# A change to a kernel

A Trainium2 kernel in raw Bass. Each change is traced through the code before it is run; then its result is given, and at the end why.

## The inputs

From the reference program:

~~~python
kernel_name = 'mk_prb_d2_jaxref_r8_f5b2c4'
~~~

The reference program's inputs, by name, type and shape:

~~~text
L0_attn_x: float32 [16, 256, 128]
L0_attn_Wq: float32 [128, 128]
L0_attn_Wk: float32 [128, 128]
L0_attn_Wv: float32 [128, 128]
L0_attn_Wo: float32 [128, 128]
L0_ffn_Wg: float32 [128, 8]
L0_ffn_bg: float32 [8]
L0_ffn_W1: float32 [8, 128, 512]
L0_ffn_b1: float32 [8, 512]
L0_ffn_W2: float32 [8, 512, 128]
L0_ffn_b2: float32 [8, 128]
L1_attn_w_qkv: float32 [128, 384]
L1_attn_w_proj: float32 [128, 128]
L1_attn_b_proj: float32 [128]
L1_ffn_W_r: float32 [128, 128]
L1_ffn_W_k: float32 [128, 128]
L1_ffn_W_v: float32 [128, 128]
L1_ffn_mu_r: float32 [128]
L1_ffn_mu_k: float32 [128]
~~~

## The kernel

This version passes the check below. Parts that the changes do not touch are left out, as marked.

~~~python
import functools
from contextlib import ExitStack
import numpy as np
import concourse.bass as bass
from concourse import mybir
P = 128
D = 128
H, DH = 16, 8
B, T = 16, 256
TOK = B * T
NT = TOK // P
GT = 4
NG = NT // GT
NE, HID, TOPK = 8, 512, 2
NC = HID // P
NS = TOK * TOPK // P + NE - 1
EPS_LN, EPS_DEN, EPS_GATE = 1e-5, 1e-6, 1e-8
BIG = 3.0e38
BIASP, NBIAS = NE * D, NE * D + D
CONSTS = {}
_at = 0
for _name, _n in (("ident", P), ("head_mask", P + H), ("cos", 2 * DH), ("sin", 2 * DH), ("first", NE),
# ... lines 23 to 26 left out
NCONST, NKEPT = _at, CONSTS["ones"][0]
# ... lines 28 to 30 left out
    def put(name, a):
        lo, hi = CONSTS[name]
        c[:, lo:hi] = a
# ... lines 34 to 52 left out
def build(nc, x_in, Wq, Wk, Wv, Wo, Wg, bg, W1, b1, W2, b2, w_qkv, w_proj, b_proj, W_r, W_k, W_v,
          mu_r, mu_k, consts, out):
    f32, f32r, bf16, i32 = mybir.dt.float32, mybir.dt.float32r, mybir.dt.bfloat16, mybir.dt.int32
    ALU, ACT, AX = mybir.AluOpType, mybir.ActivationFunctionType, mybir.AxisListType
    ds = bass.ds
    st = ExitStack()
    def sbuf(name, shape, dt=f32):
        return st.enter_context(nc.sbuf_tensor(name, shape, dt))
    def sem(name):
        return st.enter_context(nc.semaphore(name))
    xn_dram = nc.dram_tensor("xn_rows", (TOK, D), f32, kind="Internal").ap()
    y_dram = nc.dram_tensor("expert_rows", (NS * P, D), f32, kind="Internal").ap()
    cst = sbuf("cst", [P, NKEPT])
    def const(name):
        lo, hi = CONSTS[name]
        return cst[:, lo:hi]
    def passing(name):
        lo, hi = CONSTS[name]
        return cq[:, lo - NKEPT:hi - NKEPT]
    ident = const("ident")
    x_sb = sbuf("x_sb", [P, NT, D])
    NB = 4
    xn = [sbuf(f"xn{p}", [P, GT, D]) for p in range(NB)]
    xT = [sbuf(f"xT{p}", [P, GT, P]) for p in range(2)]
    NQ = 3 * D + NE
    DA = D + H
    NW = 2 * D + DA
# ... lines 80 to 82 left out
    NX = 4
    w1 = [sbuf(f"w1_{n}", [P, HID]) for n in range(NX)]
    b1T = sbuf("b1T", [P, NE * NC])
    w2_sb = sbuf("w2_sb", [P, NE * NC, D])
# ... lines 87 to 96 left out
    bias3 = sbuf("bias3", [P, NBIAS], bf16)
    ones_bf = sbuf("ones_bf", [P, P], bf16)
# ... lines 99 to 131 left out
    slot_exp = sbuf("slot_exp", [1, NS], i32)
    slot_at = sbuf("slot_at", [1, NS], i32)
    slot_tok = sbuf("slot_tok", [P, NS], i32)
    AHEAD = 6
    xg = [sbuf(f"xg{n}", [P, D]) for n in range(NX)]
    ye = [sbuf(f"ye{n}", [P, D]) for n in range(NX)]
    xgT = [sbuf(f"xgT{n}", [P, P]) for n in range(2)]
    hidT = xT
    E9 = DH + 1
    HED = H * E9 * DH
# ... lines 142 to 144 left out
    def kept(r, p):
        return 2 if r else p
# ... lines 147 to 153 left out
    def routing(b, lo, n):
        return b[:, lo * NT * NE:(lo + n) * NT * NE]
# ... lines 156 to 167 left out
    def row(n):
        return r32[:, n, :]
    y_tok, yT0 = sbuf("y_tok", [P, 2 * D])[:, :], sbuf("yT0", [P, 2 * P])[:, :]
    ps_all = st.enter_context(nc.psum_tensor("banks", [P, 8 * 512], f32))
    ps = [ps_all[:, n * 512:(n + 1) * 512] for n in range(8)]
# ... lines 173 to 176 left out
    bias_in, bias_split, bias_rows = sem("bias_in"), sem("bias_split"), sem("bias_rows")
# ... lines 178 to 194 left out
    w2_in = sem("w2_in")
    xgT_ps, xgT_ready, up_ps, gelu_ready = sem("xgT_ps"), sem("xgT_ready"), sem("up_ps"), sem("gelu_ready")
    down_ps, ye_ready = sem("down_ps"), sem("ye_ready")
# ... lines 198 to 205 left out
    ITS = NG // 2
    def from_(g, n):
        return not isinstance(g, int) or g >= n
    def till(g, n):
        return not isinstance(g, int) or g <= n
    def moments(v, layer, g, n):
        for k in range(GT):
            last = nc.vector.bn_stats(stats[n][:, k, :], x_sb[:, ds(g * GT + k, 1), :])
        last.then_inc(ln_stats[layer], 1)
        v.wait_ge(ln_stats[layer], g + 1)
        for k in range(GT):
            last = nc.vector.bn_aggr(mv[n][:, k, :], stats[n][:, k, :])
        last.then_inc(ln_mv[layer], 1)
    def deviation(pool, layer, g, n):
        pool.wait_ge(ln_mv[layer], g + 1)
        nc.gpsimd.tensor_tensor(ve[n][:, :], mv[n][:, :, 1], eps4[:, :], ALU.add).then_inc(ve_ready[layer], 1)
        pool.wait_ge(ve_ready[layer], g + 1)
        nc.gpsimd.tensor_tensor(rstd[n][:, :], ve[n][:, :], mhalf[:, :], ALU.pow).then_inc(rstd_part[layer], 1)
        pool.wait_ge(rstd_part[layer], g + 1)
        nc.gpsimd.tensor_tensor(minus[n][:, :], mv[n][:, :, 0], rstd[n][:, :], ALU.mult).then_inc(shift_part[layer], 1)
        pool.wait_ge(shift_part[layer], g + 1)
        nc.gpsimd.tensor_tensor(shift[n][:, :], zero4[:, :], minus[n][:, :], ALU.subtract).then_inc(rstd_ready[layer], 1)
# ... lines 228 to 241 left out
    def keep_warm(n, bank=2):
        for _ in range(n):
            nc.tensor.matmul(ps[bank], zeros_bf[:, :], zeros_bf[:, :].unsqueeze(1).broadcast_to([P, 4, P]),
                             start=True, stop=True)
    def xT_tensor(pe, g, p):
        pe.wait_ge(xn_ready[0], g + 1)
        if from_(g, 2):
            pe.wait_ge(xT_ready, g - 1)
        for k in range(GT):
            last = nc.tensor.transpose(ps[p][:, k * P:(k + 1) * P], xn[g % NB][:, k, :], ident)
        last.then_inc(xT_ps, 1)
    NV = NQ - 2 * D
    def values1_tensor(pe, g, p):
        pe.wait_ge(xT_ready, g + 1)
        for h in range(2):
            if g:
                pe.wait_ge(v_raw, g * 2 + h - 1)
            for t in range(2):
                last = nc.tensor.matmul(ps[6 + h][:, t * NV:(t + 1) * NV], xT[p][:, 2 * h + t, :], w_in[:, 2 * D:NQ],
                                        start=True, stop=True)
            last.then_inc(v_ps, 1)
    def queries1_tensor(pe, g, h, p):
        if g:
            pe.wait_ge(rope_ready, g * 2 + h - 1)
        for t in range(2):
            last = nc.tensor.matmul(ps[4 + h][:, t * 2 * D:(t + 1) * 2 * D], xT[p][:, 2 * h + t, :], w_in[:, 0:2 * D],
                                    start=True, stop=True)
        last.then_inc(qk_ps, 1)
    def xT_scalar(act, g, p):
        act.wait_ge(xT_ps, g + 1)
        if from_(g, 2):
            act.wait_ge(qk_ps, (g - 1) * 2)
        nc.scalar.copy(xT[p][:, :, :].rearrange("p a b -> p (a b)"), ps[p]).then_inc(xT_ready, 1)
    def values1_scalar(act, g, h):
        act.wait_ge(v_ps, g * 2 + h + 1)
        nc.scalar.copy(qkv3[:, ds(g * GT + 2 * h, 2), 2 * D:NQ],
                       ps[6 + h][:, 0:2 * NV].rearrange("p (t c) -> p t c", t=2)).then_inc(v_raw, 1)
    def by_position(name):
        return const(name).rearrange("p (t d) -> p t d", d=DH).unsqueeze(2).broadcast_to([P, 2, 2 * H, DH])
    def rope_products(v, g, h):
        v.wait_ge(qk_ps, g * 2 + h + 1)
        raw = ps[4 + h].rearrange("p (t h d) -> p t h d", t=2, d=DH)
        for name, a in (("cos", qkv3), ("sin", qk_exp)):
            last = nc.vector.tensor_tensor(a[:, ds(g * GT + 2 * h, 2), 0:2 * D].rearrange("p t (h d) -> p t h d", d=DH),
                                           raw, by_position(name), ALU.mult)
        last.then_inc(rope_ready, 1)
    def split_biases(pool):
        pool.wait_ge(bias_in, 16 * 5)
        nc.gpsimd.tensor_copy(bias_part[:, 0, :], bias_sp[:, :]).then_inc(bias_split, 1)
        pool.wait_ge(bias_split, 1)
        nc.gpsimd.tensor_tensor(bias_rest[:, 0, :], bias_sp[:, :], bias_part[:, 0, :], ALU.subtract).then_inc(bias_split, 1)
        pool.wait_ge(bias_split, 2)
        nc.gpsimd.tensor_copy(bias_part[:, 1, :], bias_rest[:, 0, :]).then_inc(bias_split, 1)
        pool.wait_ge(bias_split, 3)
        nc.gpsimd.tensor_tensor(bias_rest[:, 1, :], bias_rest[:, 0, :], bias_part[:, 1, :], ALU.subtract).then_inc(bias_split, 1)
        pool.wait_ge(bias_split, 4)
        nc.gpsimd.tensor_copy(bias_part[:, 2, :], bias_rest[:, 1, :]).then_inc(bias_split, 1)
    def rope_terms(g, f):
        half = DH // 2
        q = qkv3[:, ds(g * GT, GT), 0:2 * D].rearrange("p t (h d) -> p t h d", d=DH)
        e = qk_exp[:, ds(g * GT, GT), :].rearrange("p t (h d) -> p t h d", d=DH)
        return q[:, :, :, f * half:(f + 1) * half], e[:, :, :, (1 - f) * half:(2 - f) * half]
    def rope_sum(pool, g):
        pool.wait_ge(rope_ready, g * 2 + 2)
        for f in range(2):
            a, b = rope_terms(g, f)
            last = nc.gpsimd.tensor_tensor(a, a, b, ALU.add)
        last.then_inc(rot_ready, 1)
    BY_VECTOR = (NG - 2, NG - 1)
    def rope_sum_vector(v, g, f):
        v.wait_ge(rope_ready, g * 2 + 2)
        a, b = rope_terms(g, f)
        nc.vector.tensor_tensor(a, a, b, ALU.add).then_inc(rot_last, 1)
    def exp_relu(act, g):
        if g in BY_VECTOR:
            act.wait_ge(rot_last, 2 * BY_VECTOR.index(g) + 2)
        else:
            act.wait_ge(rot_ready, g + 1)
        nc.scalar.activation(qk_exp[:, ds(g * GT, GT), :], qkv3[:, ds(g * GT, GT), 0:2 * D], ACT.Exp).then_inc(exp_part, 1)
        if g < NG - 1:
            relu(act, g)
    def relu(act, g):
        act.wait_ge(exp_part, g + 1)
        q = qkv3[:, ds(g * GT, GT), 0:2 * D]
        nc.scalar.activation(q, q, ACT.Relu).then_inc(phi_parts, 1)
    CHUNKS = ((0, NT),)
    NBLOCK = NT + NG
    BLOCKS = NBLOCK * NE
    by_group = ps[3][:, 0:BLOCKS].rearrange("p (g c) -> p g c", g=NG)
    tile_ranks, totals = by_group[:, :, 0:GT * NE], by_group[:, :, GT * NE:]
    def rank_tensor(pe, c):
# ... lines 333 to 335 left out
        if c == 0:
            pe.wait_ge(bias_zero, 1)
            nc.tensor.matmul(o, ones_bf[32:64, :], bias3[32:64, 0:BLOCKS], start=True, stop=False,
                             skip_group_check=True)
        for i in range(lo, hi):
            behind_it = i + i // GT + 1
            nc.tensor.matmul(o[:, behind_it * NE:], ones_bf[:, :],
                             m_bf[:, i, :].unsqueeze(1).broadcast_to([P, NBLOCK - behind_it, NE]),
                             start=False, stop=False, skip_group_check=True)
        nc.tensor.matmul(tile_ranks[:, lo // GT:hi // GT, :], tri_bf[:, :],
                         m_bf[:, lo:hi, :].rearrange("p (g i) e -> p g (i e)", i=GT),
                         start=False, stop=False, skip_group_check=True).then_inc(rank_ps, 1)
    def starts_tensor(pe):
        pe.wait_ge(starts_ready, 1)
        nc.tensor.matmul(ps[3][:, 0:BLOCKS], ones_bf[:, :], starts[:, :].unsqueeze(1).broadcast_to([P, NBLOCK, NE]),
                         start=False, stop=True, skip_group_check=True).then_inc(places_ps, 1)
    def turns_tensor(pe):
        pe.wait_ge(turn_key, 1)
        pe.wait_ge(v_raw, NG * 2)
        nc.tensor.matmul(ps[6][:, 0:NSP], ones_r[:, :].bitcast(f32), by_turn[:, 0, :], start=True, stop=True
                         ).then_inc(turn_keys, 1)
        keep_warm(6)
        pe.wait_ge(turn_ready, 1)
        pe.wait_ge(w_late_ready, 1)
        nc.tensor.matmul(ps[7][:, 0:NSP], row_mat[:, :], turn_hot[:, :], start=True, stop=True).then_inc(slots_ps, 1)
        nc.tensor.matmul(ps[1][0:1, 0:NSP], expert_bf[:, :], turn_hot[:, :], start=True, stop=True).then_inc(exp_ps, 1)
    READY_AT = (20, 25)
    SUMS_AT = tuple(1 + i * 33 // 16 + 2 * sum(i > n for n in READY_AT) for i in range(NT + 2))
    def gather(pool, j):
        n = j % NX
        if j >= NX:
            pool.wait_ge(xgT_ps, j - NX + 1)
        pool.indirect_dma_start(out=xg[n][:, :], out_offset=None, in_=xn_dram,
                                in_offset=bass.IndirectOffsetOnAxis(ap=slot_tok[:, j:j + 1], axis=0)
                                ).then_inc(xg_in[n], 16)
    def slots_till(g):
        return min((g + 1) * GT * TOPK + NE - 1, NS)
    def gather_y(pool, g, n):
        k, i = n // GT, g * GT + n % GT
        if n == 0:
            for m in range(NX):
                pool.wait_ge(ye_out[m], 16 * len(range(m, slots_till(g), NX)))
            pool.wait_ge(phi_ready, 2 * (g + 1))
        pool.indirect_dma_start(out=y_moe[:, i, k, :], out_offset=None, in_=y_dram,
                                in_offset=bass.IndirectOffsetOnAxis(ap=ranki[:, 0, k, i:i + 1], axis=0)
                                ).then_inc(y_in[g], 16)
    Y_SHARED, Y_LAST, Y_BEHIND = 5 * N8, 12, 4
    Y_AT = ([slots_till(0) + 2 + q * 6 // 5 for q in range(Y_SHARED)]
            + [NS - AHEAD + q // 2 for q in range(Y_LAST)])
    def gathers_y(pool, lo, n):
        for q in range(lo, min(lo + n, NG * N8)):
            gather_y(pool, q // N8, q % N8)
    def store(sp, base, s, at):
        j, n = slot(base, s), s % NX
        sp.wait_ge(ye_ready, j + 1)
        sp.dma_start(y_dram.rearrange("(s r) d -> s r d", r=P)[ds(at, 1), :, :].rearrange("a r d -> r (a d)"), ye[n][:, :]
                     ).then_inc(ye_out[n], 16)
    def slot(base, s):
        return base + s
    def load_w1(sp, base, s, e):
        j, n = slot(base, s), s % NX
        if from_(j, NX):
            sp.wait_ge(up_ps, j - NX + 1)
        sp.dma_start(w1[n][:, :], W1[ds(e, 1), :, :].rearrange("a f h -> f (a h)")).then_inc(w1_in[n], 16)
    def xg_transpose(pe, base, s):
        j, n = slot(base, s), s % NX
        pe.wait_ge(xg_in[n], (base // NX + s // NX + 1) * 16)
        if from_(j, 1):
            pe.wait_ge(xgT_ready, j)
        batches = sum(at + 2 < j for at in Y_STEP)
        if batches:
            pe.wait_ge(yT_ready, batches)
        nc.tensor.transpose(ps[6][:, 0:P], xg[n][:, :], ident).then_inc(xgT_ps, 1)
    def up(pe, base, s):
        j, p, n = slot(base, s), s % 2, s % NX
        pe.wait_ge(w1_in[n], (base // NX + s // NX + 1) * 16)
        pe.wait_ge(xgT_ready, j + 1)
        if from_(j, 2):
            pe.wait_ge(gelu_ready, j - 1)
        for c in range(NC):
            last = nc.tensor.matmul(ps[3 + p][:, c * P:(c + 1) * P], w1[n][:, c * P:(c + 1) * P], xgT[p][:, :],
                                    start=True, stop=True)
        last.then_inc(up_ps, 1)
    def down(pe, base, s, e):
        j, p = slot(base, s), s % 2
        pe.wait_ge(gelu_ready, j + 1)
        if from_(j, 1):
            pe.wait_ge(ye_ready, j)
        else:
            pe.wait_ge(w2_in, 16 * NE)
            pe.wait_ge(bias_rows, 16 * 6)
        y = ps[7][:, 0:D]
        nc.tensor.matmul(y, ones_bf[:, :], bias3[:, ds(e * D, D)], start=True, stop=False)
        for c in range(NC):
            last = nc.tensor.matmul(y, hidT[p][:, c, :], w2_sb[:, ds(e * NC + c, 1), :],
                                    start=False, stop=(c == NC - 1))
        last.then_inc(down_ps, 1)
    def xgT_copy(act, base, s):
        j, p = slot(base, s), s % 2
        act.wait_ge(xgT_ps, j + 1)
        if from_(j, 2):
            act.wait_ge(up_ps, j - 1)
        nc.scalar.copy(xgT[p][:, :], ps[6][:, 0:P]).then_inc(xgT_ready, 1)
    def gelu(act, base, s, e):
        j, p = slot(base, s), s % 2
        act.wait_ge(up_ps, j + 1)
        if from_(j, 2):
            act.wait_ge(down_ps, j - 1)
        for c in range(NC):
            last = nc.scalar.activation(hidT[p][:, c, :], ps[3 + p][:, c * P:(c + 1) * P], ACT.Gelu_apprx_tanh,
                                        bias=b1T[:, ds(e * NC + c, 1)])
        last.then_inc(gelu_ready, 1)
    def out_copy(act, base, s):
        j, n = slot(base, s), s % NX
        act.wait_ge(down_ps, j + 1)
        if from_(j, NX):
            act.wait_ge(ye_out[n], (base // NX + s // NX) * 16)
        nc.scalar.copy(ye[n][:, :], ps[7][:, 0:D]).then_inc(ye_ready, 1)
    def some(base, s):
        return not isinstance(base, int) or 0 <= base + s < NS
    def expert_tensor(pe, base, s, expert, between=None, batch=None):
        if base + s == -1:
            up(pe, base, s + 1)
        if some(base, s + 2):
            xg_transpose(pe, base, s + 2)
        if batch is not None:
            attn_transpose(pe, batch)
        if some(base, s + 1) and base + s != -1:
            up(pe, base, s + 1)
        e = expert(base + s) if some(base, s) else None
        if between:
            between()
        if some(base, s):
            down(pe, base, s, e)
    def expert_scalar(act, base, s, expert, between=None, batch=None):
        if batch is not None:
            act.wait_ge(yT_ps, batch + 1)
        if some(base, s + 2):
            xgT_copy(act, base, s + 2)
        if batch is not None:
            attn_yT(act, batch)
        if some(base, s + 1):
            gelu(act, base, s + 1, expert(base + (s + 1)))
        if between:
            between()
        if some(base, s):
            out_copy(act, base, s)
    def phi(v, b, p):
        v.wait_ge(phi_parts, b // 2 + 1)
        nc.vector.scalar_tensor_tensor(out=phib[p][:, :, :], in0=qk_exp[:, ds(b * 2, 2), :], scalar=1.0,
                                       in1=qkv3[:, ds(b * 2, 2), 0:2 * D], op0=ALU.min, op1=ALU.add).then_inc(phi_ready, 1)
    def outer_of(r):
        return outer[r].rearrange("p (h e d) -> p h e d", e=E9, d=DH)
    def attn_keys(act, b, r, p):
        act.wait_ge(phi_ready, b + 1)
        if b >= 1:
            act.wait_ge(high_ready, b * 2 - 1 + r)
            act.wait_ge(low_ready, b * 2 - 1 + r)
        nc.scalar.copy(outer_of(r)[:, :, DH, :], phib[p][:, r, D:2 * D].rearrange("p (h d) -> p h d", d=DH)
                       ).then_inc(den_ready, 1)
    def attn_outer(v, b, r, p):
        k = phib[p][:, r, D:2 * D].rearrange("p (h d) -> p h d", d=DH)
        vv = qkv3[:, ds(b * 2 + r, 1), 2 * D:3 * D].rearrange("p a (e h) -> p h (a e)", h=H)
        if from_(b, 1):
            v.wait_ge(high_ready, b * 2 - 1 + r)
            v.wait_ge(low_ready, b * 2 - 1 + r)
        if r == 0:
            v.wait_ge(phi_ready, b + 1)
        nc.vector.tensor_tensor(outer_of(r)[:, :, 0:DH, :],
                                k.unsqueeze(2).broadcast_to([P, H, DH, DH]),
                                vv.unsqueeze(3).broadcast_to([P, H, DH, DH]), ALU.mult).then_inc(outer_ready, 1)
    def attn_high(act, b, r, p):
        i = b * 2 + r
        act.wait_ge(outer_ready, i + 1)
        act.wait_ge(den_ready, i + 1)
        if from_(b, 2 - r):
            act.wait_ge(cum_ps, b * 2 - (0 if r else 2))
        nc.scalar.copy(high[kept(r, p)], outer[r]).then_inc(high_ready, 1)
    def attn_low(v, b, r, p):
        v.wait_ge(high_ready, b * 2 + r + 1)
        n = kept(r, p)
        nc.vector.tensor_tensor(low[n], outer[r], high[n].bitcast(f32), ALU.subtract).then_inc(low_ready, 1)
    HEADS = ((0, 5), (5, 10), (10, H))
    def attn_cumsum(pe, b, r, p):
# ... lines 520 to 522 left out
        pe.wait_ge(low_ready, i + 1)
        parts = [(tri_r, kept(r, p))] + ([(ones_r, kept(0, p))] if r else [])
        for n, (lo, hi) in enumerate(HEADS):
            cols = slice(lo * E9 * DH, hi * E9 * DH)
            o = ps[n][:, 0:(hi - lo) * E9 * DH]
            for m, (w, at) in enumerate(parts):
                nc.tensor.matmul(o, w[:, :], high[at][:, cols], start=(m == 0), stop=False)
                last = nc.tensor.matmul(o, w[:, :], low[at][:, cols], start=False, stop=(m == len(parts) - 1))
        last.then_inc(cum_ps, 1)
    def attn_apply(v, b, r, p):
        i = b * 2 + r
        v.wait_ge(cum_ps, i + 1)
        if from_(i, 1):
            v.wait_ge(sums_ready, i)
        q = phib[p][:, r, 0:D].rearrange("p (h d) -> p h d", d=DH)
        for n, (lo, hi) in enumerate(HEADS):
            last = nc.vector.tensor_tensor(
                cq4[:, lo:hi, :, :], ps[n][:, 0:(hi - lo) * E9 * DH].rearrange("p (h e d) -> p h e d", e=E9, d=DH),
                q[:, lo:hi, :].unsqueeze(2).broadcast_to([P, hi - lo, E9, DH]), ALU.mult)
        last.then_inc(cq_ready, 1)
    def attn_sums(v, i, r):
        v.wait_ge(cq_ready, i + 1)
        if i >= 2 and r == 0:
            v.wait_ge(y_ready, i // 2)
        nc.vector.tensor_reduce(sums[:, r, :, :], cq4, AX.X, ALU.add).then_inc(sums_ready, 1)
    def attn_reciprocal(v, b):
        v.wait_ge(sums_ready, 2 * b + 2)
        nc.vector.reciprocal(rden, sums[:, :, :, DH]).then_inc(rden_ready, 1)
    def attn_divide(v, b):
        v.wait_ge(rden_ready, b + 1)
        if from_(b, 1):
            v.wait_ge(yT_ps, b)
        nc.vector.scalar_tensor_tensor(out=y_tok.rearrange("p (t h e) -> p t h e", t=2, e=DH),
                                       in0=rden.unsqueeze(3).broadcast_to([P, 2, H, DH]), scalar=1.0 / EPS_DEN,
                                       in1=sums[:, :, :, 0:DH], op0=ALU.min, op1=ALU.mult).then_inc(y_ready, 1)
    Y_COLS = slice(P, 3 * P)
    def attn_transpose(pe, b):
        pe.wait_ge(y_ready, b + 1)
        for t in range(2):
            last = nc.tensor.transpose(ps[6][:, P + t * P:P + (t + 1) * P], y_tok[:, t * P:(t + 1) * P], ident)
        last.then_inc(yT_ps, 1)
    def attn_yT(act, b):
        act.wait_ge(yT_ps, b + 1)
        if from_(b, 1):
            act.wait_ge(o_ps, b)
        nc.scalar.copy(yT0, ps[6][:, Y_COLS]).then_inc(yT_ready, 1)
    def attn_tokens_bank(pe):
        nc.tensor.matmul(ps[5][:, 0:2 * D], zeros_bf[:, :], zeros_bf[:, :].unsqueeze(1).broadcast_to([P, 2, P]),
                         start=True, stop=False, skip_group_check=True).then_inc(tokens_bank, 1)
    def attn_tokens(act, b):
        if b == 0:
            act.wait_ge(tokens_bank, 1)
        else:
            act.wait_ge(x_attn, b)
        nc.scalar.copy(ps[5][:, 0:2 * D].rearrange("p (t c) -> p t c", t=2), x_sb[:, 2 * b:2 * b + 2, :]
                       ).then_inc(tokens_put, 1)
    def attn_project(pe, b):
        pe.wait_ge(tokens_put, b + 1)
        pe.wait_ge(yT_ready, b + 1)
        for t in range(2):
            last = nc.tensor.matmul(ps[5][:, t * D:(t + 1) * D], yT0[:, t * P:(t + 1) * P], wT[:, 0, :],
                                    start=False, stop=True, skip_group_check=True)
        last.then_inc(o_ps, 1)
    def attn_x(act, b):
        act.wait_ge(o_ps, b + 1)
        nc.scalar.copy(x_sb[:, 2 * b:2 * b + 2, :], ps[5][:, 0:2 * D].rearrange("p (t c) -> p t c", t=2)
                       ).then_inc(x_attn, 1)
    Y_STEP = [SUMS_AT[2 * b + 2] + 1 for b in range(B)]
    def steps(eng, expert_step, even, odd, first=None, second=None, third=None, last=None):
        for j in range(-2, SUMS_AT[-1] + 2):
            if first and j == SUMS_AT[0] - 2:
# ... lines 594 to 607 left out
    def view(n):
        at[0] += n
        return qkv[:, at[0] - n:at[0]]
    GP = GT * P
# ... lines 612 to 642 left out
    def x1_of(g):
        return x_sb[:, ds(g * GT, GT), :].rearrange("p a c -> p (a c)")
    def combine(v, g, lo=0, hi=GT):
        def part(n, k):
            i = g * GT + n
            return nc.vector.scalar_tensor_tensor(out=x_sb[:, i, :], in0=y_moe[:, i, k, :], scalar=sel[k][:, i:i + 1],
                                                  in1=x_sb[:, i, :], op0=ALU.mult, op1=ALU.add)
# ... lines 650 to 657 left out
    def x1_moments(v, g):
        v.wait_ge(x1_tile, (g + 1) * GT)
        moments(v, 1, g, g)
    def xT2_transpose(pe, g):
        pe.wait_ge(xn_ready[1], g + 1)
        if from_(g, 1):
            pe.wait_ge(xT2_ready, g)
        else:
            pe.wait_ge(cq_ready, NT)
        if from_(g, 3):
            pe.wait_ge(yT1_ready, g - 2)
        for n in range(GT):
            last = nc.tensor.transpose(ps[1][:, n * P:(n + 1) * P], xn[g % NB][:, n, :], ident)
        last.then_inc(xT2_ps, 1)
    def xT2_of(p):
        return xT2[p].rearrange("p (b t) -> p b t", t=T + 1)
    def xT2_copy(act, g, p):
        act.wait_ge(xT2_ps, g + 1)
        if from_(g, 2):
            act.wait_ge(q_ps, g - 1)
            act.wait_ge(mixed, g - 1)
        nc.scalar.copy(xT2_of(p)[:, :, 1:T + 1], ps[1].rearrange("p (b t) -> p b t", t=T)).then_inc(xT2_ready, 1)
    def mu_scalar(act, g, p):
        act.wait_ge(xT2_ready, g + 1)
        if from_(g, 2):
            act.wait_ge(kf_ps, g - 1)
        for m in range(2):
            last = nc.scalar.activation(mix_t[p][m].rearrange("p (b t) -> p b t", t=T), xT2_of(p)[:, :, 1:T + 1],
                                        ACT.Copy, scale=mu[:, m:m + 1])
        last.then_inc(mu_x, 1)
    def mix(v, g, p):
        v.wait_ge(mu_x, g + 1)
        for m in range(2):
            t = mix_t[p][m].rearrange("p (b t) -> p b t", t=T)
            last = nc.vector.scalar_tensor_tensor(out=t, in0=xT2_of(p)[:, :, 0:T], scalar=one_mu[:, m:m + 1],
                                                  in1=t, op0=ALU.mult, op1=ALU.add)
        last.then_inc(mixed, 1)
    def phi_k_vector(v, g):
        v.wait_ge(kparts, g + 1)
        if from_(g, 1):
            v.wait_ge(KV_ps, g)
        nc.vector.scalar_tensor_tensor(out=phi_k, in0=e_k, scalar=1.0, in1=r_k, op0=ALU.min, op1=ALU.add
                                       ).then_inc(phik_ready, 1)
    def phi_q_vector(v, g):
        v.wait_ge(qparts, g + 1)
        if from_(g, 1):
            v.wait_ge(nd_ps, g)
        nc.vector.scalar_tensor_tensor(out=phi_q, in0=e_q, scalar=1.0, in1=r_q, op0=ALU.min, op1=ALU.add
                                       ).then_inc(phiq_ready, 1)
    def square_keys(v, g):
        v.wait_ge(relu_ready, g + 1)
        if from_(g, 1):
            v.wait_ge(vf_ps, g)
        nc.vector.tensor_tensor(k_act, k_relu, k_relu, ALU.mult).then_inc(kact_ready, 1)
    def mask_KV(v, g):
        v.wait_ge(KV_ps, g + 1)
        if from_(g, 1):
            v.wait_ge(nd_ps, g)
        nc.vector.tensor_tensor(kvm, ps[0].rearrange("p (b c) -> p b c", b=2)[:, :, 0:DA],
                                const("head_mask").unsqueeze(1).broadcast_to([P, 2, DA]), ALU.mult
                                ).then_inc(KV_ready, 1)
    def divide(v, g):
        v.wait_ge(nd_ps, g + 1)
        nc.vector.reciprocal(rcp, nd_bank[:, :, D:DA]).then_inc(rcp_ready, 1)
        v.wait_ge(rcp_ready, g + 1)
        if from_(g, 1):
            v.wait_ge(yT1_ps, g)
        nc.vector.tensor_tensor(y1.rearrange("p (n h d) -> p n h d", h=H, d=DH),
                                nd_bank[:, :, 0:D].rearrange("p n (h d) -> p n h d", d=DH),
                                rcp.unsqueeze(3).broadcast_to([P, GT, H, DH]), ALU.mult).then_inc(y1_ready, 1)
    def ffn(v, g, p):
        v.wait_ge(vf_ps, g + 1)
        v.wait_ge(tanh_ready, g + 1)
        if from_(g, 2):
            v.wait_ge(out_done[p], g // 2 * 16)
        nc.vector.scalar_tensor_tensor(out=res[p], in0=tanh_r, scalar=1.0, in1=ps[5], op0=ALU.add, op1=ALU.mult
                                       ).then_inc(ffn_ready, 1)
    def add_x1(pool, g, p):
        pool.wait_ge(ffn_ready, g + 1)
        nc.gpsimd.tensor_tensor(res[p], res[p], x1_of(g), ALU.add).then_inc(rest_ready, 1)
    def finish(v, g, p):
        v.wait_ge(rest_ready, g + 1)
        v.wait_ge(pr_ps, g + 1)
        nc.vector.tensor_tensor(res[p], ps[4], res[p], ALU.add).then_inc(res_ready, 1)
    def k_scalar(act, g):
        act.wait_ge(kv_ps, g + 1)
        if from_(g, 1):
            act.wait_ge(phik_ready, g)
            act.wait_ge(KV_ps, g)
        nc.scalar.activation(e_k.rearrange("p (n c) -> p n c", c=D), kv_bank[:, :, 0:D], ACT.Exp)
        nc.scalar.activation(r_k.rearrange("p (n c) -> p n c", c=D), kv_bank[:, :, 0:D], ACT.Relu).then_inc(kparts, 1)
        nc.scalar.copy(v_aug[:, :, 0:D], kv_bank[:, :, D:2 * D]).then_inc(v_ready, 1)
    def q_scalar(act, g):
        act.wait_ge(q_ps, g + 1)
        if from_(g, 1):
            act.wait_ge(phiq_ready, g)
        nc.scalar.activation(e_q, ps[7], ACT.Exp)
        nc.scalar.activation(r_q, ps[7], ACT.Relu).then_inc(qparts, 1)
    def yT1_copy(act, g):
        act.wait_ge(yT1_ps, g + 1)
        if from_(g, 1):
            act.wait_ge(pr_ps, g)
        nc.scalar.copy(yT1, ps[1]).then_inc(yT1_ready, 1)
    def keys_scalar(act, g):
        act.wait_ge(kf_ps, g + 1)
        if from_(g, 1):
            act.wait_ge(kact_ready, g)
        nc.scalar.activation(k_relu, ps[5], ACT.Relu).then_inc(relu_ready, 1)
    def gate_scalar(act, g):
        act.wait_ge(r_ps, g + 1)
        if from_(g, 1):
            act.wait_ge(ffn_ready, g)
        nc.scalar.activation(tanh_r, ps[4], ACT.Tanh, scale=0.5).then_inc(tanh_ready, 1)
    def kv_tensor(pe, g, p):
        pe.wait_ge(xT2_ready, g + 1)
        if from_(g, 1):
            pe.wait_ge(v_ready, g)
        else:
            pe.wait_ge(gelu_ready, NS)
            pe.wait_ge(cq_ready, NT)
        for n in range(GT):
            last = nc.tensor.matmul(kv_bank[:, n, :], xT2_of(p)[:, n // 2, 1 + (n % 2) * P:1 + (n % 2) * P + P],
                                    wqkv2[:, D:3 * D], start=True, stop=True)
        last.then_inc(kv_ps, 1)
    def q_tensor(pe, g, p):
        if from_(g, 1):
            pe.wait_ge(y1_ready, g)
        else:
            pe.wait_ge(ye_ready, NS)
            pe.wait_ge(xgT_ready, NS)
        nc.tensor.matmul(ps[7], wqkv2[:, 0:D], xT2_of(p)[:, :, 1:T + 1], start=True, stop=True).then_inc(q_ps, 1)
    def y1_transpose(pe, g):
        pe.wait_ge(y1_ready, g + 1)
        pe.wait_ge(xT2_ready, min(g + 3, NG) if isinstance(g, int) else g + 3)
        for n in range(GT):
            last = nc.tensor.transpose(ps[1][:, n * P:(n + 1) * P], y1[:, n * P:(n + 1) * P], ident)
        last.then_inc(yT1_ps, 1)
    def gates_tensor(pe, g, p):
        pe.wait_ge(mixed, g + 1)
        if from_(g, 1):
            pe.wait_ge(tanh_ready, g)
        if from_(g, 2):
            pe.wait_ge(res_ready, g - 1)
        for n in range(GT):
            last = nc.tensor.matmul(ps[4][:, n * P:(n + 1) * P], mix_t[p][0][:, n * P:(n + 1) * P], wT[:, 1, :],
                                    start=True, stop=True)
        last.then_inc(r_ps, 1)
    def keys_tensor(pe, g, p):
        if from_(g, 1):
            pe.wait_ge(ffn_ready, g)
        else:
            pe.wait_ge(x_attn, B)
        nc.tensor.matmul(ps[5], wT[:, 2, :], mix_t[p][1], start=True, stop=True).then_inc(kf_ps, 1)
    def project2_tensor(pe, g):
        pe.wait_ge(yT1_ready, g + 1)
        pe.wait_ge(tanh_ready, min(g + 2, NG) if isinstance(g, int) else g + 2)
        nc.tensor.matmul(ps[4], ones_bf[:, :], bias3[:, BIASP:BIASP + D].unsqueeze(1).broadcast_to([P, GT, D]),
                         start=True, stop=False, skip_group_check=True)
        for n in range(GT):
            last = nc.tensor.matmul(ps[4][:, n * P:(n + 1) * P], yT1[:, n * P:(n + 1) * P], wproj[:, :],
                                    start=False, stop=(n == GT - 1), skip_group_check=True)
        last.then_inc(pr_ps, 1)
    def KV_tensor(pe, g):
        pe.wait_ge(phik_ready, g + 1)
        pe.wait_ge(v_ready, g + 1)
        if from_(g, 1):
            pe.wait_ge(KV_ready, g)
        for b in range(2):
            for r in range(2):
                n = 2 * b + r
                last = nc.tensor.matmul(ps[0][:, b * 256:b * 256 + DA], phi_k[:, n * D:(n + 1) * D],
                                        v_aug[:, n, :], start=(r == 0), stop=(r == 1))
        last.then_inc(KV_ps, 1)
    def values_tensor(pe, g):
        pe.wait_ge(kact_ready, g + 1)
        for n in range(GT):
            last = nc.tensor.matmul(ps[5][:, n * P:(n + 1) * P], k_act[:, n * P:(n + 1) * P], wT[:, 3, :],
                                    start=True, stop=True)
        last.then_inc(vf_ps, 1)
    def nd_tensor(pe, g):
        pe.wait_ge(KV_ready, g + 1)
        pe.wait_ge(phiq_ready, g + 1)
        if from_(g, 1):
            pe.wait_ge(y1_ready, g)
        for n in range(GT):
            last = nc.tensor.matmul(nd_bank[:, n, 0:DA], phi_q[:, n * P:(n + 1) * P], kvm[:, n // 2, :],
                                    start=True, stop=True)
        last.then_inc(nd_ps, 1)
    AHEAD2 = 3
    def group_tensor(pe, g, p):
# ... lines 848 to 850 left out
        keys_tensor(pe, g, p)
        if g and till(g, NG - 2):
            xT2_transpose(pe, g + 1)
        q_tensor(pe, g, p)
# ... lines 855 to 861 left out
    LAST, LASTP, HALF = NG - 1, (NG - 1) % 2, GT // 2
    def out_half(h):
        return ps[2 * h][:, 0:HALF * P]
# ... lines 865 to 890 left out
    def last_scalar(act):
        g = LAST
        k_scalar(act, g)
        q_scalar(act, g)
        gate_scalar(act, g)
        yT1_copy(act, g - 1)
        keys_scalar(act, g)
        act.wait_ge(pr_ps, g)
        for h in range(2):
            act.wait_ge(yT1_half_ps, h + 1)
            nc.scalar.copy(yT1[:, h * HALF * P:(h + 1) * HALF * P], ps[2 * h + 1][:, h * HALF * P:(h + 1) * HALF * P]
                           ).then_inc(yT1_half, 1)
# ... lines 903 to 955 left out
            mu_scalar(act, g + 1, 1 - p)
        if till(g, NG - 3):
            normalise(act, 1, g + 2)
    def group_pool(pool, g, p):
        if till(g, NG - 2):
            add_x1(pool, g, p)
        if g + AHEAD2 < NG:
            deviation(pool, 1, g + AHEAD2, g + AHEAD2)
        gathers_y(pool, len(Y_AT) + g * Y_BEHIND, Y_BEHIND)
    def groups(eng, group):
        for g in range(NG - 1):
            group(eng, g, g % 2)
    def place_of(eng):
        reg = eng.alloc_register("place")
        def place(j):
            eng.reg_load(reg, slot_at[0:1, ds(j, 1)])
            return eng.snap(reg, min_val=0, max_val=NS - 1)
        return place
    def expert_of(eng):
        reg = eng.alloc_register("expert")
        def expert(j):
            eng.reg_load(reg, slot_exp[0:1, ds(j, 1)])
            return eng.snap(reg, min_val=0, max_val=NE - 1)
        return expert
    with nc.Block() as block:
        @block.sync
        def _(sp):
            def load_x(g):
                tiles = slice(g * GT, (g + 1) * GT)
                sp.dma_start(x_sb[:, tiles, :],
                             x_in.rearrange("b t d -> (b t) d").rearrange("(n p) d -> p n d", p=P)[:, tiles, :]
                             ).then_inc(x_loaded[g], 16)
            load_x(0)
            load_x(1)
            sp.wait_ge(wts_in, 16 * 4)
            for g in range(2, NG):
                load_x(g)
            for n, w in enumerate((Wo, W_r, W_k, W_v)):
                sp.dma_start(w_raw[:, 3 + n, :], w).then_inc(w_late_in, 16)
            sp.dma_start(w_raw[0:NE * NC, 7, :], b1.rearrange("e (c p) -> (e c) p", p=P)).then_inc(w_late_in, 16)
            sp.dma_start(bg_sb[:, :], bg.rearrange("(a e) -> a e", a=1).broadcast_to([P, NE])).then_inc(bias_in, 16)
            sp.dma_start(bias_sp[:, 0:BIASP // P], b2.rearrange("e h -> (e h)").rearrange("(p c) -> p c", p=P)).then_inc(bias_in, 16)
            sp.dma_start(bias_sp[:, BIASP // P:NBIAS // P], b_proj.rearrange("(p c) -> p c", p=P)).then_inc(bias_in, 16)
            sp.dma_start(mu[:, 0:1], mu_r.rearrange("(p c) -> p c", p=P)).then_inc(bias_in, 16)
            sp.dma_start(mu[:, 1:2], mu_k.rearrange("(p c) -> p c", p=P)).then_inc(bias_in, 16)
            def save(g):
                n = g % NB
                sp.wait_ge(xn_ready[0], g + 1)
                sp.dma_start(xn_dram.rearrange("(n p) d -> p n d", p=P)[:, g * GT:(g + 1) * GT, :], xn[n][:, :, :]
                             ).then_inc(xn_saved[n], 16)
# ... lines 1006 to 1015 left out
            for n in range(3):
                for lo, hi in ((0, BIASP), (BIASP, NBIAS)):
                    sp.dma_start(bias3[n:n + 1, lo:hi].rearrange("a (p c) -> a p c", p=P),
                                 bias_part[:, n, lo // P:hi // P]).then_inc(bias_rows, 16)
            rows = y_dram.rearrange("(p r) d -> p (r d)", p=P)
            for lo in range(0, NS * D, NT * D):
                n = min(NT * D, NS * D - lo)
                sp.dma_start(rows[:, lo:lo + n], x_sb[:, :, :].rearrange("p n d -> p (n d)")[:, 0:n]).then_inc(y_filled, 16)
            def load_w2(e):
                sp.wait_ge(tab_ps, e + 1)
                sp.dma_start(w2_sb[:, e * NC:(e + 1) * NC, :], W2[e, :, :].rearrange("(c p) f -> p c f", p=P)
                             ).then_inc(w2_in, 16)
            sp.wait_ge(exp_ready, 1)
            expert, place = expert_of(sp), place_of(sp)
            for s in range(NX):
                load_w1(sp, 0, s, expert(s))
                load_w2(2 * s)
                load_w2(2 * s + 1)
            sp.wait_ge(idx_ready, 2)
            sp.wait_ge(y_filled, 16 * 3)
            for j in range(NX, NS + NX + 1):
                if j < NS:
                    load_w1(sp, j - j % NX, j % NX, expert(j))
                if j > NX:
                    m = j - NX - 1
                    store(sp, m - m % NX, m % NX, place(m))
            def save_out(g, p):
                sp.wait_ge(res_ready, g + 1)
                sp.dma_start(out.rearrange("b t d -> (b t) d").rearrange("(n p) d -> p n d", p=P)[:, ds(g * GT, GT), :],
                             res[p].rearrange("p (n d) -> p n d", n=GT)).then_inc(out_done[p], 16)
            for g in range(NG - 1):
# ... lines 1047 to 1056 left out
        def _(act):
# ... lines 1058 to 1090 left out
            nc.scalar.activation(wT[:, 3, :], ps[0][:, 3 * P:4 * P], ACT.Copy, scale=0.5)
            nc.scalar.copy(b1T[:, :], ps[1][:, 0:NE * NC]).then_inc(w_late_ready, 1)
            for g in range(1, NG - 1):
                exp_relu(act, g)
# ... lines 1095 to 1106 left out
            def even(i):
                if i >= 3 and i % 2:
                    attn_x(act, i // 2 - 1)
                    if i < NT:
                        attn_tokens(act, i // 2)
                if i == NT:
                    mu_scalar(act, 0, 0)
            def last():
                act.wait_ge(pads, 3)
                xT2_copy(act, 0, 0)
            def odd(i):
                if i + 2 < NT:
                    attn_keys(act, i // 2 + 1, i % 2, 1 - i // 2 % 2)
                    attn_high(act, i // 2 + 1, i % 2, 1 - i // 2 % 2)
                if NT - 6 <= i < NT - 2:
                    lo = i % 2 * 2
                    normalise(act, 1, (i - (NT - 6)) // 2, lo, lo + 2)
                if i == 3:
                    relu(act, NG - 1)
                if i == NT:
                    act.wait_ge(warmed, 1)
                    nc.scalar.activation(scrap["scalar"], scrap["zero"], ACT.Exp)
            def first():
                act.wait_ge(pool_const, 4)
                nc.scalar.activation(scrap["scalar"], scrap["zero"], ACT.Gelu_apprx_tanh).then_inc(warmed, 1)
                attn_tokens(act, 0)
                attn_keys(act, 0, 0, 0)
                attn_keys(act, 0, 1, 0)
            def second():
                attn_high(act, 0, 0, 0)
            def third():
                attn_high(act, 0, 1, 0)
# ... lines 1139 to 1144 left out
        def _(pool):
# ... lines 1146 to 1150 left out
            for g in range(NG):
                if g not in BY_VECTOR:
                    rope_sum(pool, g)
                if g + 5 < NG:
# ... lines 1155 to 1161 left out
            for j in range(AHEAD):
                gather(pool, j)
            for j in range(NS):
                if j + AHEAD < NS:
                    gather(pool, j + AHEAD)
                for q, at in enumerate(Y_AT):
# ... lines 1168 to 1175 left out
        def _(pe):
# ... lines 1177 to 1195 left out
            for n in range(4):
                nc.tensor.transpose(ps[0][:, n * P:(n + 1) * P], w_raw[:, 3 + n, :], ident)
            nc.tensor.transpose(ps[1][:, 0:NE * NC], w_raw[0:NE * NC, 7, :], ident[0:NE * NC, 0:NE * NC]
                                ).then_inc(w_late_ps, 1)
            keep_warm(13)
            for c in range(len(CHUNKS)):
                rank_tensor(pe, c)
            keep_warm(5)
            starts_tensor(pe)
            keep_warm(8)
            turns_tensor(pe)
            keep_warm(10, 0)
            for g in range(NG):
                pe.wait_ge(hot_by_tile, g + 1)
                pe.wait_ge(hot_by_row, g + 1)
                for n in range(N8):
                    last = nc.tensor.matmul(ps[2][:, 0:2 * NSP], hot_lo[g][:, n // 2, :, n % 2],
                                            hot_val[g % 2][:, :, n // 2, :, n % 2],
                                            start=(g == 0 and n == 0), stop=False, skip_group_check=True)
                last.then_inc(tab_ps, 1)
                keep_warm(2 if g + 1 < NG else 20, 0)
            pe.wait_ge(rope_ready, NG * 2)
            attn_tokens_bank(pe)
            pe.wait_ge(exp_ready, 1)
            pe.wait_ge(late_in, 16 * 2)
            pe.wait_ge(idx_ready, 2)
            expert = expert_of(pe)
            def even(i):
                if i >= 3 and i % 2:
                    attn_project(pe, i // 2 - 1)
                if i == NT:
                    kv_tensor(pe, 0, 0)
                if i < NT:
                    attn_cumsum(pe, i // 2, i % 2, i // 2 % 2)
            def odd(i):
                if i == NT:
                    xT2_transpose(pe, 1)
            def last():
                xT2_transpose(pe, 0)
            steps(pe, lambda pe, base, s, between=None, batch=None: expert_tensor(pe, base, s, expert, between, batch),
                  even, odd, last=last)
            groups(pe, group_tensor)
            last_tensor(pe)
        @block.vector
        def _(v):
            TT, TS, RED = nc.vector.tensor_tensor, nc.vector.tensor_scalar, nc.vector.tensor_reduce
            nc.vector.memset(zeros_bf[:, :], 0.0).then_inc(zeros_ready, 1)
            nc.vector.memset(bias3[:, :], 0.0).then_inc(bias_zero, 1)
            v.wait_ge(consts_in, 16)
            def loaded_moments(g):
                v.wait_ge(x_loaded[g], 16)
                moments(v, 0, g, g)
            n_route = [0]
            def done(ins):
                n_route[0] += 1
                ins.then_inc(route, 1)
                v.wait_ge(route, n_route[0])
# ... lines 1253 to 1255 left out
                def per_tile(a):
                    return a.unsqueeze(2).broadcast_to([P, n, NE])
                def per_expert(a):
                    return a.unsqueeze(1).broadcast_to([P, n, NE])
# ... lines 1260 to 1290 left out
            v.wait_ge(rank_ps, len(CHUNKS))
            done(TS(e8i[:, 0, :], totals[:, NG - 1, :], float(P - 1), None, ALU.add))
            done(TS(e8i[:, 1, :], e8i[:, 0, :], 7, None, ALU.logical_shift_right))
            done(nc.vector.tensor_copy(e8[:, 0, :], e8i[:, 1, :]))
            done(TT(upto8[:, :, :], const("upto").rearrange("p (a e) -> p a e", e=NE),
# ... lines 1296 to 1309 left out
            done(nc.vector.scalar_tensor_tensor(out=turn[:, 3:4], in0=turn[:, 1:2], scalar=float(P), in1=turn[:, 2:3],
                                                op0=ALU.mult, op1=ALU.add))
            TS(by_turn[:, 0, :], ident[:, 0:NSP], turn[:, 3:4], None, ALU.mult).then_inc(turn_key, 1)
            flat = "p k (g i) e -> p k g (i e)"
            done(TT(prod.rearrange(flat, i=GT), tile_ranks.unsqueeze(1).broadcast_to([P, TOPK, NG, GT * NE]),
# ... lines 1315 to 1318 left out
            done(RED(turn[:, 4:5], by_turn[:, 1, :], AX.X, ALU.add))
            TS(turn_hot[:, :], row_no2[:, 0:NSP, 0], turn[:, 4:5], None, ALU.is_equal).then_inc(turn_ready, 1)
            done(nc.vector.tensor_copy(ranki[:, 0, :, :], rank[:, :, :]))
            TS(ranki[:, 1, :, :], ranki[:, 0, :, :], 7, None, ALU.logical_shift_right)
# ... lines 1323 to 1329 left out
            v.wait_ge(exp_ps, 1)
            nc.vector.tensor_copy(slot_exp[:, :], ps[1][0:1, 0:NS]).then_inc(exp_ready, 1)
            v.wait_ge(xT_ready, NG)
            v.wait_ge(qk_ps, NG * 2)
            v.wait_ge(w_late_ps, 1)
            def hot(o, numbers, n, at):
                return TT(o, numbers[:, 0:n, :].unsqueeze(1).broadcast_to([P, N8 // 2, n, 2]), pairs(at, n), ALU.is_equal)
            def pairs(a, n):
                return a.rearrange("p (j t) -> p j t", t=2).unsqueeze(2).broadcast_to([P, N8 // 2, n, 2])
            def slots_hot(g):
                if g >= 2:
                    v.wait_ge(hot_by_tile, g - 1)
                    v.wait_ge(hot_by_row, g - 1)
                hot(hot_hi[g % 2], slot_no2, NSP, pos_hi[:, g, :]).then_inc(hot_ready, 1)
# ... lines 1344 to 1357 left out
            done(nc.vector.tensor_copy(tab[:, :], ps[2][:, NSP:NSP + NS]))
            TT(slot_tok[:, :], ps[2][:, 0:NS], tab[:, :], ALU.add).then_inc(idx_ready, 1)
            v.wait_ge(slots_ps, 1)
            nc.vector.tensor_copy(slot_at[:, :], ps[7][0:1, 0:NS]).then_inc(idx_ready, 1)
            rope_products(v, NG - 1, 1)
            for f in range(2):
# ... lines 1364 to 1366 left out
            def gates():
                done(nc.vector.reciprocal(row(8), row(5)))
                done(TT(row(7), row(6), row(8), ALU.mult))
                done(nc.vector.scalar_tensor_tensor(out=row(9), in0=row(8), scalar=EPS_GATE, in1=row(7), op0=ALU.add, op1=ALU.add))
                done(nc.vector.reciprocal(row(3), row(9)))
                TT(sel[0][:, :], row(8), row(3), ALU.mult)
                done(TT(sel[1][:, :], row(7), row(3), ALU.mult))
# ... lines 1374 to 1411 left out
_INS = ['L0_attn_x', 'L0_attn_Wq', 'L0_attn_Wk', 'L0_attn_Wv', 'L0_attn_Wo', 'L0_ffn_Wg', 'L0_ffn_bg', 'L0_ffn_W1',
        'L0_ffn_b1', 'L0_ffn_W2', 'L0_ffn_b2', 'L1_attn_w_qkv', 'L1_attn_w_proj', 'L1_attn_b_proj', 'L1_ffn_W_r',
        'L1_ffn_W_k', 'L1_ffn_W_v', 'L1_ffn_mu_r', 'L1_ffn_mu_k']
def kernel(**inputs):
# ... lines 1416 to 1419 left out
    for name in _INS:
        a = np.ascontiguousarray(inputs[name])
        arrays[f"in_{name}"] = a
        args.append(nc.dram_tensor(f"in_{name}", a.shape, mybir.dt.from_np(a.dtype), kind="ExternalInput").ap())
    arrays["in_consts"] = constant_table()
    args.append(nc.dram_tensor("in_consts", (P, NCONST), mybir.dt.float32, kind="ExternalInput").ap())
    out = nc.dram_tensor("out_0", (B, T, D), mybir.dt.float32, kind="ExternalOutput").ap()
# ... lines 1427 to 1430 left out
~~~

## The check

Each version is built for the chip and then run in the instruction-level simulator with its race detector on. The run must end, and the outputs must be finite and agree with the reference within bounds. A version can fail by a data race, a semaphore race, a deadlock, NaN or inf, wrong values, a read of memory that it has not written, or a refusal by the build. The simulator fills memory that was never written with NaN and refuses most reads of bytes that still belong to an earlier tile.

## Change 1, to the kernel above

~~~diff
--- before.py
+++ after.py
@@ -406,25 +406,26 @@
         if batches:
             pe.wait_ge(yT_ready, batches)
         nc.tensor.transpose(ps[6][:, 0:P], xg[n][:, :], ident).then_inc(xgT_ps, 1)
+    SLOT_BANKS = (4, 7, 3)
+    def slot_bank(j):
+        return ps[SLOT_BANKS[j % 3]]
     def up(pe, base, s):
         j, p, n = slot(base, s), s % 2, s % NX
         pe.wait_ge(w1_in[n], (base // NX + s // NX + 1) * 16)
         pe.wait_ge(xgT_ready, j + 1)
-        if from_(j, 2):
-            pe.wait_ge(gelu_ready, j - 1)
+        if from_(j, 3):
+            pe.wait_ge(ye_ready, j - 2)
         for c in range(NC):
-            last = nc.tensor.matmul(ps[3 + p][:, c * P:(c + 1) * P], w1[n][:, c * P:(c + 1) * P], xgT[p][:, :],
+            last = nc.tensor.matmul(slot_bank(j)[:, c * P:(c + 1) * P], w1[n][:, c * P:(c + 1) * P], xgT[p][:, :],
                                     start=True, stop=True)
         last.then_inc(up_ps, 1)
     def down(pe, base, s, e):
         j, p = slot(base, s), s % 2
         pe.wait_ge(gelu_ready, j + 1)
-        if from_(j, 1):
-            pe.wait_ge(ye_ready, j)
-        else:
+        if not from_(j, 1):
             pe.wait_ge(w2_in, 16 * NE)
             pe.wait_ge(bias_rows, 16 * 6)
-        y = ps[7][:, 0:D]
+        y = slot_bank(j)[:, 0:D]
         nc.tensor.matmul(y, ones_bf[:, :], bias3[:, ds(e * D, D)], start=True, stop=False)
         for c in range(NC):
             last = nc.tensor.matmul(y, hidT[p][:, c, :], w2_sb[:, ds(e * NC + c, 1), :],
@@ -442,7 +443,7 @@
         if from_(j, 2):
             act.wait_ge(down_ps, j - 1)
         for c in range(NC):
-            last = nc.scalar.activation(hidT[p][:, c, :], ps[3 + p][:, c * P:(c + 1) * P], ACT.Gelu_apprx_tanh,
+            last = nc.scalar.activation(hidT[p][:, c, :], slot_bank(j)[:, c * P:(c + 1) * P], ACT.Gelu_apprx_tanh,
                                         bias=b1T[:, ds(e * NC + c, 1)])
         last.then_inc(gelu_ready, 1)
     def out_copy(act, base, s):
@@ -450,7 +451,7 @@
         act.wait_ge(down_ps, j + 1)
         if from_(j, NX):
             act.wait_ge(ye_out[n], (base // NX + s // NX) * 16)
-        nc.scalar.copy(ye[n][:, :], ps[7][:, 0:D]).then_inc(ye_ready, 1)
+        nc.scalar.copy(ye[n][:, :], slot_bank(j)[:, 0:D]).then_inc(ye_ready, 1)
     def some(base, s):
         return not isinstance(base, int) or 0 <= base + s < NS
     def expert_tensor(pe, base, s, expert, between=None, batch=None):
@@ -773,7 +774,7 @@
         if from_(g, 1):
             pe.wait_ge(v_ready, g)
         else:
-            pe.wait_ge(gelu_ready, NS)
+            pe.wait_ge(ye_ready, NS - 2)
             pe.wait_ge(cq_ready, NT)
         for n in range(GT):
             last = nc.tensor.matmul(kv_bank[:, n, :], xT2_of(p)[:, n // 2, 1 + (n % 2) * P:1 + (n % 2) * P + P],
@@ -796,6 +797,8 @@
         pe.wait_ge(mixed, g + 1)
         if from_(g, 1):
             pe.wait_ge(tanh_ready, g)
+        else:
+            pe.wait_ge(ye_ready, NS - 1)
         if from_(g, 2):
             pe.wait_ge(res_ready, g - 1)
         for n in range(GT):
~~~

### Trace

1. The diff, hunk by hunk.
   - `SLOT_BANKS = (4, 7, 3)` and `slot_bank(j)`: PSUM bank by `j % 3`.
   - `up`: output moves from `ps[3 + p]` to `slot_bank(j)`. The wait `gelu_ready >= j - 1` from j = 2 becomes `ye_ready >= j - 2` from j = 3.
   - `down`: output moves from `ps[7]` to `slot_bank(j)`. The `ye_ready >= j` wait goes, and the j = 0 waits on `w2_in` and `bias_rows` stay.
   - `gelu` and `out_copy`: read `slot_bank(j)`.
   - `kv_tensor`, g = 0: `gelu_ready >= NS` becomes `ye_ready >= NS - 2`.
   - `gates_tensor`, g = 0: new wait `ye_ready >= NS - 1`.

2. Counts. TOK = 4096, so NS = 8192 // 128 + 7 = 71, slots 0 to 70. Banks: slot 0 in 4, 1 in 7, 2 in 3, 3 in 4. At the end slot 68 (68 % 3 = 2) is in bank 3, slot 69 in bank 4, slot 70 in bank 7. The Python loop in `steps` runs over integers and the callees test `0 <= base + s < NS`, so `j % 3` is taken on an integer as far as the printed lines show; the body of `steps` is left out.

3. Does a slot share its own bank safely between `up` and `down`? `up(j)` writes four 128-column pieces, 512 fp32, one whole bank. `gelu(j)` waits `up_ps >= j + 1` and reads all of it. `down(j)` waits `gelu_ready >= j + 1`, put on the last of the four activations; ScalarE is a strict FIFO, so all four reads are done before `down` writes columns 0:128. `out_copy(j)` waits `down_ps >= j + 1`. One slot is a closed chain.

4. Could `start=True` of the bias matmul spoil something? The Trainium skill's PSUM page says it clears the written-bits of the whole bank in the written quadrants. The up results in that bank were already read by `gelu`, and no other accumulation group lives there. The weight matmuls with `start=False` follow on columns 0:D, whose bits the bias matmul has just set. They add onto the bias as intended. The four up matmuls are complete single groups on disjoint columns, so their clears lose no sum.

5. Does reuse after three slots hold? `up(3)` writes bank 4, last used by slot 0; it waits `ye_ready >= 1`, which is `out_copy(0)`. `up(4)` waits 2, which is `out_copy(1)`, for bank 7. Middle trip: `up(40)` (bank 7) waits 38, `out_copy(37)`, and 37 % 3 = 1. Last: `up(70)` waits 68, `out_copy(67)`, bank 7. `out_copy` alone of the printed lines increments `ye_ready`, in slot order on ScalarE. The older gelu read is behind it by way of `down_ps` and `gelu_ready`. Every reuse is ordered.

6. Do neighbouring slots collide on a bank? At step j TensorE does transpose(j+2) in bank 6, `up(j+1)`, then `down(j)`; ScalarE does `xgT_copy(j+2)`, `gelu(j+1)`, `out_copy(j)`. TensorE may run on to `up(j+2)` while `out_copy(j)` is pending, and those are different residues mod 3. `up(j+3)` is the first on the old bank and step 5 orders it. Without the old wait, `down(j+1)` may run while `out_copy(j)` reads: again different banks.

7. Who used banks 4, 7 and 3 before slots 0, 1 and 2?
   - Bank 4: the query matmuls, read by `rope_products`; `pe.wait_ge(rope_ready, NG * 2)` precedes the steps.
   - Bank 7: values, covered by `v_raw >= NG * 2` in `turns_tensor`, then the turn result read by the `slot_at` copy. That copy makes the second increment of `idx_ready`, and `pe.wait_ge(idx_ready, 2)` precedes the steps. So `up(1)` writing bank 7 earlier than the old `down(0)` is closed.
   - Bank 3: ranks, read by VectorE in the `done(TT(prod...` line. That line is followed by the completion wait in `done`, and VectorE increments `idx_ready` later. `up(2)` is after it.

   No printed line writes these banks during the steps: cumsum uses `ps[n]` for n in 0..2, tokens use bank 5, and transposes use 6 and 1. The waits at the head of `attn_cumsum` are left out but are not changed.

8. Do the other buffers lose protection through the removed waits? `xgT[p]` is guarded in `xgT_copy` by `up_ps >= j - 1`. `hidT[p]` is guarded in `gelu` by `down_ps >= j - 1`. `ye[n]` is guarded by `ye_out[n]` in `out_copy`, and `w1[n]` by `up_ps` in `load_w1`. None of them leaned on the altered waits.

9. Could the new wait in `up` hang? At step j, `up(j+1)` needs `ye_ready >= j - 1`, so `out_copy(j-2)`, which ScalarE issues at its step j - 2, needing `down(j-2)`, issued by TensorE at its step j - 2. The old `down(j-1)` already demanded that same value one step before. The demand is no stronger than the previous one; no new cycle arises there.

10. `kv_tensor(0)`: which banks does `kv_bank` hold? Its definition is left out. It spans 4 x 256 columns, two banks. Its waits on `cq_ready` (cumsum, banks 0 to 2) and formerly `gelu_ready` (banks 3 and 4) point to banks 2 and 3, since `ps[4]` and `ps[5]` belong to gates and keys. The last slot in bank 3 is 68, and `ye_ready >= 69` is `out_copy(68)`. The count fits. With `SUMS_AT[32]` = 1 + 66 + 4 = 71, step 71 is past ScalarE's step 68, so the wait is met.

11. Bank 4 in layer two: did `gates_tensor(0)` rely on the old gelu wait? That wait covered it, and the new branch does so now. `from_(0, 1)` is false, so `ye_ready >= 70` applies, meaning `out_copy(69)`, the last user of bank 4. `from_(g, 2)` remains a separate `if`. Slot 69's down is issued inside the steps, so the count arrives.

12. Bank 7 in layer two: slot 70 ends there. `q_tensor(0)` keeps `ye_ready >= NS`, which is `out_copy(70)`. Later writes of bank 7 follow on the same queue. `nd_bank` is not printed; `nd_tensor` waits `phiq_ready`, which comes behind `q_tensor` and its reads, so an `nd_bank` reaching into bank 7 is also covered.

13. Legality and semaphores: all new operands are fp32 PSUM slices within one bank, written by TensorE and read by ScalarE. No semaphore is added or cleared, and `ye_ready` has one incrementing engine, so every wait has a single meaning.

14. Weighing: no fault follows from the printed lines. The riskiest new access is `kv_tensor(0)` and `gates_tensor(0)` writing banks just left by the experts, closed by `ye_ready >= NS - 2` and `ye_ready >= NS - 1`, which match slots 68 and 69 exactly. In the steady state `ye_ready >= j - 2` closes the reuse. The remaining doubt is the left-out bank views and `steps`. The forecast is a pass.

Verdict before the run: it passes the check (chance of passing: 92 in 100).

### Result

The version passed the check. It also gave the right result on a Trainium2 chip.

## Why change 1 passed

A near version failed with a data race:

~~~text
PsumBankConflict: PSUM bank conflict (core 0): PE WRITE(banks) and the earlier Activation READ(banks) both use PSUM bank 7, partitions 0-31, and nothing orders them: the earlier instruction is Activation instruction #117 and engine PE is only synchronized with Activation instructions through #115.
Prior Instruction I-1687 : ACT TensorCopy wait:S[down_ps]>=1 out=[dt.float32@ye0_set:[[128, 128], [1, 128]]] in=[dt.float32@banks_set+3584:[[4096, 128], [1, 128]]]  update:S[ye_ready]++1
[cut]
~~~

From that version to this one (the hunks that bear on the fault; 5 others are left out):

~~~diff
--- before.py
+++ after.py
@@ -407,36 +407,28 @@
             pe.wait_ge(yT_ready, batches)
         nc.tensor.transpose(ps[6][:, 0:P], xg[n][:, :], ident).then_inc(xgT_ps, 1)
+    SLOT_BANKS = (4, 7, 3)
+    def slot_bank(j):
+        return ps[SLOT_BANKS[j % 3]]
     def up(pe, base, s):
         j, p, n = slot(base, s), s % 2, s % NX
         pe.wait_ge(w1_in[n], (base // NX + s // NX + 1) * 16)
         pe.wait_ge(xgT_ready, j + 1)
-        if from_(j, 2):
-            pe.wait_ge(gelu_ready, j - 1)
+        if from_(j, 3):
+            pe.wait_ge(ye_ready, j - 2)
         for c in range(NC):
-            last = nc.tensor.matmul(ps[3 + p][:, c * P:(c + 1) * P], w1[n][:, c * P:(c + 1) * P], xgT[p][:, :],
+            last = nc.tensor.matmul(slot_bank(j)[:, c * P:(c + 1) * P], w1[n][:, c * P:(c + 1) * P], xgT[p][:, :],
                                     start=True, stop=True)
         last.then_inc(up_ps, 1)
-    NY, NBIASES = 6, 3
-    def result(j):
-        n = j % NY
-        return ps[7][:, n * D:(n + 1) * D] if n < 4 else ps[5][:, (n - 2) * D:(n - 1) * D]
-    def down_biases(pe, j, expert):
-        if j == 0:
-            pe.wait_ge(w2_in, 16 * NE)
-            pe.wait_ge(bias_rows, 16 * 6)
-        slots = range(j, min(j + NBIASES, NS))
-        if slots[-1] >= NY:
-            pe.wait_ge(ye_ready, slots[-1] - NY + 1)
-        experts = [expert(i) for i in slots]
-        for i, e in zip(slots, experts):
-            nc.tensor.matmul(result(i), ones_bf[:, :], bias3[:, ds(e * D, D)], start=True, stop=False,
-                             skip_group_check=True)
-        return experts
     def down(pe, base, s, e):
         j, p = slot(base, s), s % 2
         pe.wait_ge(gelu_ready, j + 1)
+        if not from_(j, 1):
+            pe.wait_ge(w2_in, 16 * NE)
+            pe.wait_ge(bias_rows, 16 * 6)
+        y = slot_bank(j)[:, 0:D]
+        nc.tensor.matmul(y, ones_bf[:, :], bias3[:, ds(e * D, D)], start=True, stop=False)
         for c in range(NC):
-            last = nc.tensor.matmul(result(j), hidT[p][:, c, :], w2_sb[:, ds(e * NC + c, 1), :],
-                                    start=False, stop=(c == NC - 1), skip_group_check=True)
+            last = nc.tensor.matmul(y, hidT[p][:, c, :], w2_sb[:, ds(e * NC + c, 1), :],
+                                    start=False, stop=(c == NC - 1))
         last.then_inc(down_ps, 1)
     def xgT_copy(act, base, s):
@@ -460,8 +452,7 @@
         if from_(j, NX):
             act.wait_ge(ye_out[n], (base // NX + s // NX) * 16)
-        nc.scalar.copy(ye[n][:, :], result(j)).then_inc(ye_ready, 1)
+        nc.scalar.copy(ye[n][:, :], slot_bank(j)[:, 0:D]).then_inc(ye_ready, 1)
     def some(base, s):
         return not isinstance(base, int) or 0 <= base + s < NS
-    slot_experts = []
     def expert_tensor(pe, base, s, expert, between=None, batch=None):
         if base + s == -1:
@@ -473,11 +464,9 @@
         if some(base, s + 1) and base + s != -1:
             up(pe, base, s + 1)
-        j = base + s
-        if some(base, s) and j % NBIASES == 0:
-            slot_experts[:] = down_biases(pe, j, expert)
+        e = expert(base + s) if some(base, s) else None
         if between:
             between()
         if some(base, s):
-            down(pe, base, s, slot_experts[j % NBIASES])
+            down(pe, base, s, e)
     def expert_scalar(act, base, s, expert, between=None, batch=None):
         if batch is not None:
~~~

The easiest break is a TensorE write into a bank whose result `out_copy` is still reading. With `down`'s per-slot `ye_ready` wait gone, two lines carry the order: `return ps[SLOT_BANKS[j % 3]]` puts slots 0, 1 and 2 in banks 4, 7 and 3, and `pe.wait_ge(ye_ready, j - 2)` holds `up(3)` until `out_copy(0)` has finished. `down(3)` follows behind `gelu_ready`.

The near version kept several results in one bank: its `result(j)` put slots 0 to 3 in different columns of `ps[7]`, and `down` waited only for `gelu_ready`. The message's Activation read is `out_copy(0)`: `down_ps` at least 1, `ye0`, bank 7. The PE write, which the printed part of the message does not name, is likely a weight matmul of `down(1)` into columns 128 to 255 of bank 7. `gelu(1)`, which it waits for, is issued before `out_copy(0)`, which fits PE being synchronized through #115 but not #117. `down_biases` for slots 0 to 2 also waits for no `ye_ready`, since 2 is below `NY`.

The deciding rule, in the message and on the Trainium skill's PSUM page, is that engines collide by bank and quadrant; disjoint columns do not help.

The trace in hindsight. Steps 5 and 6 decided it: reuse after three slots waits for the earlier `out_copy`, and neighbouring slots lie in different banks.

Recounted: `NS` is 71; slots 68, 69 and 70 lie in banks 3, 4 and 7; `up(40)` waits for 38 and `up(70)` for 68; `SUMS_AT[32]` is 71. One sentence of step 7 says too much: that no printed line writes these banks during the steps. `kv_tensor(pe, 0, 0)` is called from `even` inside the steps, and step 10 itself places `kv_bank` on bank 3; the wait `ye_ready >= NS - 2` that step 10 counts covers that write. The other steps hold against the printed lines.

Step 10 guessed the banks of `kv_bank`, whose definition is left out. Steps 2 and 10 lean on the left-out body of `steps`, step 7 leaves the head of `attn_cumsum` unseen, and step 12 argues around the unprinted `nd_bank`. The pass settles in the simulator that these hide no fault on the checked run, and the separate chip run gave the right result.

To carry over. When a change moves matmul results between PSUM banks and drops a wait, list for each TensorE write the last ScalarE and the last VectorE access, read or write, of that whole bank, and find the wait that covers each; separate columns of one bank need the same order.
